# A change to a kernel

A Trainium2 kernel in raw Bass. Each change is traced through the code before it is run; then its result is given, and at the end why.

## The inputs

From the reference program:

~~~python
kernel_name = 'mk_seq_preln_d1_jaxref_r8_f6f91c'
~~~

The reference program's inputs, by name, type and shape:

~~~text
L0_attn_x: float32 [16, 256, 128]
L0_attn_Wd_q_w: float32 [128, 64]
L0_attn_Wd_q_b: float32 [64]
L0_attn_Wu_q_w: float32 [64, 128]
L0_attn_Wu_q_b: float32 [128]
L0_attn_Wq_r_w: float32 [64, 128]
L0_attn_Wq_r_b: float32 [128]
L0_attn_Wk_r_w: float32 [128, 128]
L0_attn_Wk_r_b: float32 [128]
L0_attn_Wd_kv_w: float32 [128, 64]
L0_attn_Wd_kv_b: float32 [64]
L0_attn_Wu_k_w: float32 [64, 128]
L0_attn_Wu_k_b: float32 [128]
L0_attn_Wu_v_w: float32 [64, 128]
L0_attn_Wu_v_b: float32 [128]
L0_attn_Wo_w: float32 [128, 128]
L0_attn_Wo_b: float32 [128]
L0_ffn_gate_w: float32 [128, 24]
L0_ffn_gate_b: float32 [24]
L0_ffn_w1: float32 [24, 128, 512]
L0_ffn_b1: float32 [24, 512]
L0_ffn_w2: float32 [24, 512, 128]
L0_ffn_b2: float32 [24, 128]
~~~

## The kernel

This version passes the check below. Parts that the changes do not touch are left out, as marked.

~~~python
from contextlib import ExitStack
import numpy as np
import concourse.bass as bass
from concourse import mybir
F32 = mybir.dt.float32
BF16 = mybir.dt.bfloat16
U32 = mybir.dt.uint32
I32 = mybir.dt.int32
ALU = mybir.AluOpType
ACT = mybir.ActivationFunctionType
AX = mybir.AxisListType
P = 128
NB, S, D = 16, 256, 128
H, HD = 16, 8
DQ = 64
NE, DF, TOPK = 24, 512, 2
FC = DF // P
QT = S // P
T = NB * S
# ... lines 20 to 25 stand in the diff
SCALE = float(H + 2 * DQ) ** -0.5
EPS = 1e-5
REG = T + P
ROWW = D + 4
TILES = (TOPK * T + NE * (P - 1)) // P
UNROLL, SLOTS = 8, 8
TILES = -(-TILES // UNROLL) * UNROLL
CHUNK = 4
PADR = 16
EARLY = 24
FIRST_LOADS, AHEAD = 2, 4
assert (NB - 4) * S * TOPK - NE * (P - 1) >= EARLY * P and EARLY % UNROLL == 0
FIRST_PLAN, TAKEN, PADDED, PLAN = 13, 16, 20, 35
# ... lines 39 to 61 left out
def by_dimension():
    return np.arange(D).reshape(H, HD).T.reshape(-1)
def by_tile():
    return np.arange(D).reshape(2, 2, NG, HD).transpose(0, 2, 1, 3).reshape(-1)
# ... lines 66 to 94 left out
def build(nc, x_in, w_in, r_in, b2_in, w1_in, w2_in, c_in, rows_in, out):
    with ExitStack() as ctx:
        def sb(name, shape, dt=F32):
            return ctx.enter_context(nc.sbuf_tensor(name, shape, dt))
        def ps(name, shape):
            return ctx.enter_context(nc.psum_tensor(name, shape, F32))
        def sem(name):
            return ctx.enter_context(nc.semaphore(name))
        dispatched = nc.dram_tensor("dispatched", ((NE + 1) * REG, ROWW), F32, kind="Internal").ap()
        weighed_out = nc.dram_tensor("weighed_out", (2, P, S), F32, kind="Internal").ap()
        inverse_out = nc.dram_tensor("inverse_out", (H, S), F32, kind="Internal").ap()
        parts_out = nc.dram_tensor("parts_out", (2, NP, D * S), BF16, kind="Internal").ap()
# ... lines 107 to 125 left out
        rstd1 = sb("rstd1", [P, NT])
        shift1 = sb("shift1", [P, NT])
        xn = sb("xn", [P, QT, D])
        xnT = sb("xnT", [P, S])
        ct = sb("ct", [P, S])
        weighed_sb = sb("weighed_sb", [P, 2, S])
# ... lines 132 to 141 stand in the diff
        outT = sb("outT", [P, S])
        spread = w2[:, :, :, :].rearrange("p e c d -> p (e c d)")[:, 0:2 * H * S].bitcast(BF16).rearrange(
            "p (i z h s) -> p i z h s", i=2, z=2, h=H)
        qrows = [spread[:, i, 0, :, :] for i in range(2)]
        krows = [spread[:, i, 1, :, :] for i in range(2)]
        st2 = sb("st2", [P, QT, 6])
# ... lines 148 to 184 left out
        yo = [pr[i // NG][:, i % NG, 1, 0:D] for i in range(SLOTS)]
        s1 = [ps(f"s1_{i}", [P, QT, S]) for i in range(2)]
        s2 = [ps(f"s2_{i}", [P, QT, S]) for i in range(2)]
        pv = ps("pv", [P, 2, S])
        pa = ps("pa", [P, 512])
        pm = ps("pm", [P, 512])
        pb = ps("pb", [P, 512])
        tps = [pm, pb]
        hps = s2
        yps = s1
        pv_bank = pv[:, :, :].rearrange("p r s -> p (r s)")
        lead_banks = [pa, *(bank[:, :, :].rearrange("p t s -> p (t s)") for bank in s2)]
        next_banks = [*(bank[:, :, :].rearrange("p t s -> p (t s)") for bank in s1), pa]
        def own_columns(i, first, n):
            v = vm[i][:, :, :, :]
# ... lines 200 to 209 stand in the diff
        set_v, set_p, bias_st = sem("set_v"), sem("set_p"), sem("bias_st")
        id_done = sem("id_done")
        pad_st = sem("pad_st")
        s1_full, max_done, split_st, split_done = sem("s1_full"), sem("max_done"), sem("split_st"), sem("split_done")
        weighed_st, nums_in, sums_in, shift_st = sem("weighed_st"), sem("nums_in"), sem("sums_in"), sem("shift_st")
        few_in, inv_out = sem("few_in"), sem("inv_out")
# ... lines 216 to 222 stand in the diff
        s2_full, exp_done, pv_full, norm_st = sem("s2_full"), sem("exp_done"), sem("pv_full"), sem("norm_st")
        ln1_st, rstd1_st, xn_done, xb_done = sem("ln1_st"), sem("rstd1_st"), sem("xn_done"), sem("xb_done")
        xT_full, xT_done, ct_full, ct_done = sem("xT_full"), sem("xT_done"), sem("ct_full"), sem("ct_done")
        r1_full, r1_done, r2_full, r2_done = sem("r1_full"), sem("r1_done"), sem("r2_full"), sem("r2_done")
        turn_st, qk_full, qk_done = sem("turn_st"), sem("qk_full"), sem("qk_done")
        v_full, vst_done, v_done = sem("v_full"), sem("vst_done"), sem("v_done")
        wo_full, x2_done, ln2_st, rstd2_st, xn2_done = sem("wo_full"), sem("x2_done"), sem("ln2_st"), sem("rstd2_st"), sem("xn2_done")
        shift1_st = sem("shift1_st")
        x2T_full, x2T_done, gate_full, sc_done = sem("x2T_full"), sem("x2T_done"), sem("gate_full"), sem("sc_done")
        top_st, chosen_done, rank_full, rank_done = sem("top_st"), sem("chosen_done"), sem("rank_full"), sem("rank_done")
        pos_st, idx_done = sem("pos_st"), sem("idx_done")
        sent = [sem(f"sent{i}") for i in range(2)]
        plan_st, table_full, table_done, pads_out = sem("plan_st"), sem("table_full"), sem("table_done"), sem("pads_out")
        gate_st, gexp_done = sem("gate_st"), sem("gexp_done")
        tile_in = [sem(f"tile_in{i}") for i in range(SLOTS)]
        tile_out = [sem(f"tile_out{i}") for i in range(SLOTS)]
        tT_full, tT_done, ridx_done, w1_done = sem("tT_full"), sem("tT_done"), sem("ridx_done"), sem("w1_done")
        h_full, gelu_done, y_full, y_done = sem("h_full"), sem("gelu_done"), sem("y_full"), sem("y_done")
        back = [sem(f"back{i}") for i in range(NT // CHUNK)]
        inv_all = sem("inv_all")
        weighed, summed, stored = sem("weighed"), sem("summed"), sem("stored")
        final = [sem(f"final{i}") for i in range(2)]
        def wait(eng, s, value):
            if isinstance(value, int) and value <= 0:
                return
            eng.wait_ge(s, value)
        def known_count(eng, value):
            return value if isinstance(value, int) else eng.compute_val(value)
        def wait_apart(eng, s, value):
            if isinstance(value, int):
                wait(eng, s, value)
                return
            value = known_count(eng, value)
            eng.wait_ge(ld_c, 16)
            eng.wait_ge(s, value)
        def pipeline(eng, step):
            for b in range(4):
                step(b, b % 2)
            with eng.Fori(0, (NB - 8) // 2) as i:
                for odd in range(2):
                    step(i * 2 + (4 + odd), odd)
            for b in range(NB - 4, NB):
                step(b, b % 2)
        def tile_pipeline(eng, step):
            turns, early = TILES // UNROLL, EARLY // UNROLL + 1
            for n in range(early * UNROLL):
                step(n // UNROLL, n % UNROLL)
            with eng.Fori(early, turns - 1) as turn:
                for k in range(UNROLL):
                    step(turn, k)
            for k in range(UNROLL + 1):
                step(turns - 1 + k // UNROLL, k % UNROLL)
# ... lines 275 to 279 left out
        class Tile:
            def __init__(self, turn, k, ahead):
                self.n = turn * UNROLL + (k + ahead)
                self.round, self.slot = turn * (UNROLL // SLOTS) + (k + ahead) // SLOTS, (k + ahead) % SLOTS
                self.pair = self.slot % 2
                self.real = not isinstance(self.n, int) or 0 <= self.n < TILES
        def expert_of(eng, tile):
            return eng.value_load(table[0:1, 0, bass.ds(tile.n, 1)], min_val=0, max_val=NE - 1)
        class Held:
            def __init__(self, b):
# ... lines 290 to 303 stand in the diff
            xv = x_in.rearrange("p (t d) -> p t d", t=NT)
            sp.dma_start(x_all[:, 0:QT, :], xv[:, 0:QT, :]).then_inc(ld_x0, 16)
            sp.dma_start(consts[:, C_ID:C_ID + P], c_in[:, C_ID:C_ID + P]).then_inc(ld_id, 16)
            sp.dma_start(wts[:, W_D:W_KR], w_in[:, W_D:W_KR]).then_inc(ld_wd, 16)
            sp.dma_start(x_all[:, QT:2 * QT, :], xv[:, QT:2 * QT, :]).then_inc(ld_x1, 16)
            sp.dma_start(wts[:, W_KR:W_O], w_in[:, W_KR:W_O]).then_inc(ld_w, 16)
# ... lines 310 to 318 left out
            def store_parts(m):
                done, read = known_count(sp, m + 1), known_count(sp, m * SPREAD)
                wait(sp, part3_done, done)
                for half in range(2):
                    wait(sp, spread_in[half], read)
                sp.dma_start(parts_out.rearrange("z i (p s) -> p (z i) s", s=S),
                             qkp[:, :, :, :].rearrange("p z i s -> p (z i) s")).then_inc(stored_parts, 16)
            def spread_rows(m, s, half):
                stores, scored = known_count(sp, (m + 1) * 16), known_count(sp, (m - 2) * H + (half + 1) * HALF)
                wait(sp, stored_parts, stores)
                wait(sp, s2_full, scored)
                q, k = parts_out[0], parts_out[1]
                w = NP * HD
                hs = slice(half * HALF, (half + 1) * HALF)
                fs = slice(half * HALF * S, (half + 1) * HALF * S)
                sp.dma_start(krows[s][0:KR, hs, :],
                             k.rearrange("i (d f) -> (i d) f", d=HD)[:, None, fs].broadcast_to([NP * HD, NP, HALF * S])
                             ).then_inc(spread_in[half], 16)
# ... lines 337 to 346 stand in the diff
                wait(sp, nums_in, read)
                wait(sp, few_in, read)
                sp.dma_start(weighed_out.rearrange("r p s -> p r s"), weighed_sb[:, :, :]).then_inc(weighed_st, 16)
            def weighed_rows():
                return weighed_out.rearrange("r (c i x) s -> (r c i) (x s)", c=NG, i=2)
            def load_few(b):
                stores, stored_inv = known_count(sp, (b + 1) * 16), known_count(sp, b * 16)
# ... lines 354 to 356 left out
            def store_inverse(b):
                done, read = known_count(sp, b + 1), known_count(sp, b * 16)
# ... lines 359 to 361 left out
            def load_weighed(b):
                stores, used = known_count(sp, (b + 1) * 16), known_count(sp, b)
                wait(sp, weighed_st, stores)
                wait(sp, wo_full, used)
                sp.dma_start(outT[:, :], weighed_rows()[:, S:(HD + 1) * S]).then_inc(nums_in, 16)
                wait(sp, inv_out, stores)
                wait(sp, norm_st, used)
                sp.dma_start(sums[:, :], inverse_out[:, None, :].broadcast_to([H, HD, S])).then_inc(sums_in, 16)
# ... lines 370 to 380 stand in the diff
                load_weighed(b - 1)
                for k in range(FIRST_LOADS, AHEAD):
                    load_tile(Tile(0, k, 0))
                store_weighed(b)
            def step(b, s):
                held = Held(b)
                known = isinstance(b, int)
                if known and b == NB - 1:
                    last_step(b, s)
                    return
                if held.lead and not (known and b == 0):
                    spread_rows(b + 1, 1 - s, 1)
# ... lines 393 to 399 stand in the diff
                    e = (b - 2) * (NE // (NB - 4))
                    sp.dma_start(w1[:, bass.ds(e, NE // (NB - 4)), 0:DF], w1v[:, bass.ds(e, NE // (NB - 4)), :]).then_inc(ld_w1, 16)
                if known and b < 2:
# ... lines 403 to 422 stand in the diff
                sp.wait_ge(s2_full, scored)
                sp.dma_start(w2[:, es, :, :], w2v[:, es, :, :]).then_inc(ld_w2, 16)
            def unused_weights(n):
                es = slice(IN_USE + 2 * n, IN_USE + 2 * n + 2)
                sp.dma_start(w2[:, es, :, :], w2v[:, es, :, :]).then_inc(ld_w2, 16)
# ... lines 428 to 431 left out
            def first_tiles():
                sp.wait_ge(table_done, 1)
                for i in range(2):
                    sp.wait_ge(sent[i], QT * TOPK * 16 * (NB - 4) // 2)
                for k in range(FIRST_LOADS):
                    load_tile(Tile(0, k, 0))
            def load_last(b):
                sp.wait_ge(weighed_st, (b + 1) * 16)
                sp.wait_ge(norm_st, b)
                sp.dma_start(sums[:, :], weighed_rows()[:, None, 0:S].broadcast_to([H, HD, S])).then_inc(sums_in, 16)
                sp.wait_ge(wo_full, b)
                sp.dma_start(outT[:, :], weighed_rows()[:, S:(HD + 1) * S]).then_inc(nums_in, 16)
            store_parts(0)
            sp.wait_ge(neg_st, 2)
            for half in range(2):
# ... lines 447 to 456 stand in the diff
                if n == 6:
                    load_last(NB - 1)
                elif n == EARLY:
                    sp.wait_ge(table_done, 2)
                    for i in range(2):
                        sp.wait_ge(sent[i], QT * TOPK * 16 * NB // 2)
                    sp.wait_ge(pads_out, 32)
            def step(turn, k):
# ... lines 465 to 467 left out
                if isinstance(t.n, int):
                    finish_attention(t.n)
                if not isinstance(t.n, int) or t.n >= AHEAD:
# ... lines 471 to 484 left out
        def _(pe):
            def pass1(m, s, h):
                if h % HALF == 0:
                    wait(pe, spread_in[h // HALF], (m + 1) * SPREAD)
                wait(pe, max_done, m * H + (h - 1))
                for t in range(QT):
# ... lines 491 to 506 stand in the diff
                                          qrows[s][0:KR + NP, h, :], start=True, stop=True)
                mm.then_inc(s2_full, 1)
            def weigh(b, s, j, t):
                r, i = divmod(j, 2)
                if j == 0 and t == 0:
                    wait(pe, v_done, b + 1)
                    wait(pe, pv_done, b)
                wait(pe, exp_done, b * H + NG * (j + 1))
                for c in range(NG):
                    mm = nc.tensor.matmul(pv[VW * c:VW * (c + 1), r, :], vm[s][:, t, (r * NG + c) * 2 + i, :],
                                          pr[j % 2][:, c, t, :],
                                          start=(i == 0 and t == 0), stop=(i == 1 and t == QT - 1), skip_group_check=True)
                mm.then_inc(pv_full, 2)
# ... lines 520 to 522 left out
            def x_turned(b, bank):
                wait(pe, xn_done, b + 1)
                if not isinstance(b, int) or b > 1:
                    wait(pe, vst_done, b)
                for t in range(QT):
                    mm = nc.tensor.transpose(bank[:, t * P:(t + 1) * P], xn[:, t, :], ident)
                mm.then_inc(xT_full, 1)
# ... lines 530 to 532 left out
            def rotary(b, turned, full, bank):
                wq = W_U + (1 + turned) * P
                wk = W_KR + turned * P
                nc.tensor.matmul(bank[:, 0:S], wts[:, wq:wq + P], ct[:, :], start=True, stop=True)
                nc.tensor.matmul(bank[:, S:2 * S], wts[:, wk:wk + P], xnT[:, :], start=True, stop=True).then_inc(full, 1)
            def keys(turned, bank):
                wk = W_KR + turned * P
                nc.tensor.matmul(bank[:, S:2 * S], wts[:, wk:wk + P], xnT[:, :], start=True, stop=True)
            def queries(turned, full, bank):
                wq = W_U + (1 + turned) * P
                nc.tensor.matmul(bank[:, 0:S], wts[:, wq:wq + P], ct[:, :], start=True, stop=True).then_inc(full, 1)
            def keep_warm(n, bank):
                for _ in range(n):
                    nc.tensor.matmul(bank[:, 0:S], one16[:, :], one16[:, None, :].broadcast_to([P, S // P, P]), start=True, stop=True)
# ... lines 547 to 549 left out
            def values(b, bank):
                for t in range(QT):
                    mm = nc.tensor.matmul(bank[:, t * P:(t + 1) * P], ct[:, t * P:(t + 1) * P],
                                          wts[:, W_U + 4 * P:W_U + 5 * P], start=True, stop=True)
                mm.then_inc(v_full, 1)
            def project_out(b, bank):
                wait(pe, norm_st, b + 1)
                wait(pe, sc_done, min(b, NB - 2) if isinstance(b, int) else b)
                for t in range(QT):
                    mm = nc.tensor.matmul(bank[:, t * P:(t + 1) * P], outT[:, t * P:(t + 1) * P],
                                          wts[:, W_O:W_O + P], start=True, stop=True)
                mm.then_inc(wo_full, 1)
            def x2_turned(b, s, bank):
                wait(pe, xn2_done, b + 1)
                wait(pe, rank_done, min(b + 1, NB - 1) if isinstance(b, int) else b + 1)
                for t in range(QT):
                    mm = nc.tensor.transpose(bank[:, t * P:(t + 1) * P], pay[s][:, t, 0, 0:D], ident)
                mm.then_inc(x2T_full, 1)
            def gate(b, bank):
                wait(pe, x2T_done, b + 1)
                for t in range(QT):
                    mm = nc.tensor.matmul(bank[:, t * NE:(t + 1) * NE], xn2T[:, t * P:(t + 1) * P],
                                          wts[:, W_G:W_G + NE], start=True, stop=True)
                mm.then_inc(gate_full, 1)
            def rank(b):
                wait(pe, chosen_done, b + 1)
                wait(pe, x2_done, min(b + 2, NB - 2) if isinstance(b, int) else b + 2)
# ... lines 577 to 583 left out
            def turn_plan(planned, bank, free, freed):
                pe.wait_ge(plan_st, planned)
                pe.wait_ge(free, freed)
                for i in range(2):
                    mm = nc.tensor.transpose(bank[0:1, i * P:(i + 1) * P], place_[:, i:i + 1], ident)
                mm.then_inc(table_full, 1)
            def step(b, s):
# ... lines 591 to 603 stand in the diff
                    if q > 0 and g == 1 and held.attend:
                        for t in range(QT):
                            weigh(b, s, q - 1, t)
                    if held.project:
                        if h == 0:
                            wait(pe, r1_done, b + 3)
# ... lines 610 to 632 left out
                        rank(b - 3)
                    if not held.prepare and h in (8, 10, 12):
                        wait(pe, vst_done, NB)
                        keep_warm(2 + 3 * (h - 8) // 2, pb)
                    if not held.project and h in (0, 3, 6) and held.lead:
                        keep_warm(8 - 3 * (h // 6), pb)
# ... lines 639 to 645 stand in the diff
            x_turned(0, pb)
            keep_warm(3, pv[:, 0, :])
            pe.wait_ge(ld_wd, 16)
            compress(0, pb)
            pe.wait_ge(ld_w, 16)
            keys(0, lead_banks[0])
# ... lines 652 to 656 left out
            x_turned(1, pm)
            values(0, pb)
            keep_warm(3, pv[:, 0, :])
            compress(1, pm)
# ... lines 661 to 667 left out
            values(1, pm)
# ... lines 669 to 672 left out
            keep_warm(14, pv[:, 0, :])
            pe.wait_ge(obias_st, 1)
            x_turned(2, pb)
            keep_warm(4, pv[:, 0, :])
            compress(2, pb)
            keep_warm(4, pv[:, 0, :])
            pe.wait_ge(ct_done, 3)
            rotary(2, 0, r1_full, pb)
# ... lines 681 to 694 stand in the diff
            for t in range(QT):
                weigh(last, s, NQ - 1, t)
            rank(last - 2)
            pe.wait_ge(table_done, 1)
            def finish_attention(n):
                if n == 1:
                    pe.wait_ge(rank_done, NB - 1)
                    project_out(last - 1, pa)
                    pe.wait_ge(ld_w2, 16 * 12)
                elif n == 5:
                    x2_turned(last - 1, 1 - s, pa)
                    pe.wait_ge(pv_done, NB)
# ... lines 707 to 716 left out
                elif n == 21:
                    turn_plan(PLAN, pa, rank_done, NB + 1)
                elif n == EARLY - 1:
                    pe.wait_ge(table_done, 2)
                    pe.wait_ge(sc_done, NB)
# ... lines 722 to 724 left out
            def hidden(t):
                wait(pe, tT_done, t.n + 1)
                for c in range(FC):
                    mm = nc.tensor.matmul(hps[t.pair][:, :, :].rearrange("p a s -> p (a s)")[:, c * P:(c + 1) * P],
                                          w1s[t.slot % 4][:, c * P:(c + 1) * P], tT[t.pair], start=True, stop=True)
                mm.then_inc(h_full, 1)
            def result(t, e):
                wait(pe, gelu_done, t.n + 1)
                wait(pe, y_done, t.n - 1)
                for c in range(FC):
                    mm = nc.tensor.matmul(yps[t.pair][:, 0, 0:D], hT[t.pair][:, c, :],
                                          w2[:, bass.ds(e, 1), c, :].rearrange("p o d -> p (o d)"), start=(c == 0), stop=(c == FC - 1))
                mm.then_inc(y_full, 1)
            def tile_step(turn, k):
                after, now, before = Tile(turn, k, 1), Tile(turn, k, 0), Tile(turn, k, -1)
                if isinstance(now.n, int):
# ... lines 741 to 743 left out
                late = isinstance(now.n, int) and now.n == EARLY - 1
# ... lines 745 to 750 left out
                if late:
                    keep_warm(8, pv[:, 0, :])
                    turn_tile(after)
            turn_tile(Tile(0, 0, 0))
            tile_pipeline(pe, tile_step)
        @block.scalar
        def _(act):
            def exponents(b, h):
                if h % NG == 0:
                    wait(act, pv_full, b * H + (h - NG))
# ... lines 761 to 773 stand in the diff
                nc.scalar.copy(qkp[:, :, 0, :], qk[:, :].rearrange("p (z s) -> p z s", z=2)).then_inc(part1_done, 1)
            def second_part(b):
                wait(act, rest_done, b + 1)
                nc.scalar.copy(qkp[:, :, 1, :], rest[:, :].rearrange("p (z s) -> p z s", z=2)).then_inc(part2_done, 1)
            def take_xT(b, bank):
                wait(act, xT_full, b + 1)
                nc.scalar.copy(xnT[:, :], bank[:, 0:S]).then_inc(xT_done, 1)
# ... lines 781 to 783 left out
            def take_weighted(b):
                wait(act, pv_full, (b + 1) * H)
                wait(act, weighed_st, b * 16)
                nc.scalar.copy(weighed_sb[:, :, :], pv[:, :, :]).then_inc(pv_done, 1)
            def take_values(b, bank):
                wait(act, v_full, b + 1)
                wait(act, v_done, b)
                nc.scalar.copy(vst[:, :, :], bank[:, 0:S].rearrange("p (t d) -> p t d", t=QT)).then_inc(vst_done, 1)
            def normalise_x(b, t):
                act.wait_ge(shift1_st, 2 * (b // 3) if isinstance(b, int) else 10)
                wait_apart(act, xT_full, b)
                last = nc.scalar.activation(xn[:, t, :], x_all[:, bass.ds(b * QT + t, 1), :].rearrange("p o d -> p (o d)"),
                                            ACT.Identity, bias=shift1[:, bass.ds(b * QT + t, 1)],
                                            scale=rstd1[:, bass.ds(b * QT + t, 1)])
                if t == QT - 1:
                    last.then_inc(xn_done, 1)
            def normalise_rows(b, s, t):
                if t == 0:
                    wait_apart(act, sent[s], sent_before(b, s))
# ... lines 803 to 805 left out
                if t == QT - 1:
                    last.then_inc(xn2_done, 1)
            def take_x2T(b, bank):
                wait(act, x2T_full, b + 1)
                nc.scalar.copy(xn2T[:, :], bank[:, 0:S]).then_inc(x2T_done, 1)
            def step(b, s):
# ... lines 812 to 820 stand in the diff
                        freed_weights(q)
                    if held.prepare:
                        if h < QT:
                            normalise_x(b + 3, h)
                        elif h == 9:
                            take_xT(b + 3, pb)
                        elif h == 10:
                            take_ct(b + 3, pb)
                    if held.project:
# ... lines 830 to 842 left out
            def freed_weights(j):
                es = slice(8 + j, 13 + j, 4)
                act.wait_ge(s2_full, (NB - 1) * H + NG * (j + 1))
                act.dma_start(w2[:, es, :, :], w2_in.rearrange("p (e c d) -> p e c d", e=NE, c=FC)[:, es, :, :]).then_inc(ld_w2, 16)
            act.wait_ge(ld_id, 16)
            nc.scalar.copy(ident16[:, :], ident).then_inc(id_done, 1)
# ... lines 849 to 852 left out
            take_xT(1, pm)
            take_values(0, pb)
            first_part(0)
            take_ct(1, pm)
            second_part(0)
            first_part(1)
            take_values(1, pm)
            second_part(1)
            take_xT(2, pb)
# ... lines 862 to 868 stand in the diff
            act.wait_ge(ld_c, 16)
            nc.scalar.activation(warm[:, :], consts[:, C_ONE:C_ONE + 1], ACT.Gelu)
            act.wait_ge(table_done, 1)
            def finish_attention(n):
                if n == 3:
                    normalise_rows(last - 1, 1 - s, 0)
# ... lines 875 to 886 left out
            def tile_step(turn, k):
# ... lines 888 to 890 left out
                if isinstance(t.n, int):
# ... lines 892 to 902 left out
            for c in range(NT // CHUNK):
                act.wait_ge(back[c], 16)
                for i in range(CHUNK):
                    t = c * CHUNK + i
                    y = chunk(c)[:, i, 1, :]
                    last = nc.scalar.activation(y, y, ACT.Copy, scale=gates[:, t, 1:2])
# ... lines 909 to 920 stand in the diff
                dve.wait_ge(ln1_st, first + last)
                for t in range(first, last):
                    nc.vector.bn_aggr(mv1[:, t, :], st1[:, t, :]).then_inc(ln1_st, 1)
            def normalise_x(b):
                dve.wait_ge(rstd1_st, 2 * (b + 1))
                wait(dve, xT_full, b)
# ... lines 927 to 1019 left out
            def sum_rows(b):
                wait(dve, pos_st, b * POS + 1)
                nc.vector.tensor_reduce(posf[:, :], ohrk[:, :, :], AX.X, ALU.add).then_inc(pos_st, 1)
# ... lines 1023 to 1042 left out
            def early_counts(h):
                full = rk[(NB - 5) % 2][:, QT, :]
                if h == 0:
                    dve.wait_ge(rank_done, NB - 3)
# ... lines 1047 to 1063 left out
                elif h == 6:
                    bound_place()
                    assert links[0] == FIRST_PLAN
                elif h == 10:
                    dve.wait_ge(table_full, 1)
                    nc.vector.tensor_copy(table[:, :, 0:EARLY], pm[0:1, 0:2 * P].rearrange("p (a s) -> p a s", a=2)[:, :, 0:EARLY]
                                          ).then_inc(table_done, 1)
                elif h == 13:
                    dve.wait_ge(table_done, 1)
                    dve.wait_ge(ld_b2, 32)
                    dve.wait_ge(ld_w1, 16 * (NB - 4))
# ... lines 1075 to 1085 left out
            def sum_places():
                link(nc.vector.tensor_reduce(place_[:, 2:4], past[:, :, :], AX.X, ALU.add))
# ... lines 1088 to 1095 left out
            def step(b, s):
                held = Held(b)
                for h in range(H):
                    q, g = divmod(h, NG)
                    if isinstance(b, int) and b == NB - 1:
                        early_counts(h)
# ... lines 1102 to 1110 stand in the diff
                        elif h == 4:
                            take_qk(b + 2, pb)
                    if held.prepare and h == 14:
                        take_rotary(b + 3, r1_full, turn1, C_COS, r1_done, True, pb)
                    if held.weigh and h == 10:
                        invert_sums(b - 1)
# ... lines 1117 to 1184 left out
            dve.wait_ge(ld_r, 16)
            dve.wait_ge(obias_full, 1)
            nc.vector.tensor_tensor(brow[:, R_O:R_O + D], pb[:, 0:D], brow[:, R_O:R_O + D], ALU.add).then_inc(obias_st, 1)
            leave(1)
            normalise_x(2)
            third_part(1)
# ... lines 1191 to 1203 stand in the diff
            best_experts(last - 2)
            expert_numbers(last - 2)
            mark(last - 2)
            mark_tokens(last - 2)
            def invert_part(b, i):
                dve.wait_ge(sums_in, (b + 1) * 16)
                half = sums[:, i * S // 2:(i + 1) * S // 2]
                nc.vector.reciprocal(half, half).then_inc(inv_all, 1)
            def pad_places():
                after = rk[s][:, QT, :]
                dve.wait_ge(rank_done, NB + 1)
                link(nc.vector.tensor_tensor(own_ends[:, :, :], after[:, None, :].broadcast_to([P, 2, NE]),
                                             consts[:, C_OWN:C_OWN + 2 * NE].rearrange("p (i e) -> p i e", i=2), ALU.mult))
                link(nc.vector.tensor_reduce(firsts[:, 0, :], own_ends[:, :, :], AX.X, ALU.add))
# ... lines 1218 to 1307 left out
            def tile_step(turn, k):
# ... lines 1309 to 1315 left out
                if isinstance(before.n, int):
                    finish_attention(before.n + 1)
            dve.wait_ge(pv_full, NB * H)
# ... lines 1319 to 1342 left out
        def _(pool):
# ... lines 1344 to 1356 left out
            def deviation_x(first, last, before, shifted):
                pool.wait_ge(ln1_st, 2 * last)
                deviation(mv1[:, first:last, 1], ve1[:, first:last], rstd1[:, first:last], rstd1_st, before)
                if shifted is None:
                    return
                nc.gpsimd.tensor_tensor(shift1[:, first:last], mv1[:, first:last, 0], powers[:, 2, 0:last - first], ALU.mult).then_inc(shift1_st, 1)
# ... lines 1363 to 1371 stand in the diff
                nc.gpsimd.tensor_tensor(mrest[:, :, :], x, xp[:, :, 0, :], ALU.subtract).then_inc(split_st, 1)
                nc.gpsimd.tensor_tensor(xp[:, :, 1, :], x, xp[:, :, 0, :], ALU.subtract).then_inc(split_st, 1)
                wait(pool, split_st, n * 3 + 3)
                nc.gpsimd.tensor_tensor(xp[:, :, 2, :], mrest[:, :, :], xp[:, :, 1, :], ALU.subtract).then_inc(split_done, 1)
            def leave(b):
                wait(pool, part1_done, b + 1)
# ... lines 1378 to 1380 left out
            def add_out_bias(b):
                wait_apart(pool, xn_done, b + 1)
                xs = x_all[:, bass.ds(b * QT, QT), :]
                nc.gpsimd.tensor_tensor(xs, xs, brow[:, None, R_O:R_O + D].broadcast_to([P, QT, D]), ALU.add).then_inc(xb_done, 1)
            def add_biases(b):
                wait(pool, r1_done, b + 1)
                nc.gpsimd.tensor_tensor(turn1[:, :], turn1[:, :], biasqk[:, :, :].rearrange("p i s -> p (i s)"),
                                        ALU.add).then_inc(turn_st, 1)
# ... lines 1389 to 1396 left out
            def give_values(b, s):
                wait_apart(pool, vst_done, b + 1)
                wait_apart(pool, pv_full, (b - 1) * H)
                nc.gpsimd.tensor_copy(own_columns(s, 1, HD),
                                      vst[:, :, :].rearrange("p t (n i d) -> p (t n) i d", n=H // 2, i=2)).then_inc(v_done, 1)
# ... lines 1402 to 1421 left out
            def make_padding():
                pool.wait_ge(part2_done, NB)
                pool.wait_ge(part3_done, NB)
                nc.gpsimd.memset(padt, 0.0).then_inc(pad_st, 1)
                pool.wait_ge(pad_st, 1)
                nc.gpsimd.tensor_copy(padt[:, :, D].bitcast(U32),
                                      consts[:, C_PAD:C_PAD + 1].broadcast_to([P, PADR])).then_inc(pad_st, 1)
# ... lines 1429 to 1456 stand in the diff
                    add_biases(b + 3)
                if isinstance(b, int) and b == NB - 1:
                    make_padding()
            def minus_one(i, half):
                hs = slice(half * HALF, (half + 1) * HALF)
                nc.gpsimd.memset(spread[64:96, i, 1, hs, :].rearrange("p h s -> p (h s)"), -1.0).then_inc(neg_st, 1)
# ... lines 1463 to 1474 left out
            add_biases(0)
# ... lines 1476 to 1479 left out
            add_biases(1)
            pool.wait_ge(set_v, 8)
            give_values(0, 0)
            pool.wait_ge(v_done, 1)
            minus_one(1, 1)
            pool.wait_ge(neg_st, 4)
            deviation_x(3 * QT, 4 * QT, 6, 0)
# ... lines 1487 to 1495 stand in the diff
            send(last - 3, 1 - s, 1)
            send(last - 2, s, 0)
            deviation_rows(last - 1)
            send(last - 2, s, 1)
            def finish_attention(n):
# ... lines 1501 to 1510 left out
            def tile_step(turn, k):
# ... lines 1512 to 1514 left out
                if isinstance(t.n, int):
# ... lines 1516 to 1525 left out
def kernel(**inputs):
    import concourse.bacc as bacc
    from concourse.bass_utils import run_bass_kernel_spmd
    a = {k.split("_", 1)[1]: np.ascontiguousarray(v) for k, v in inputs.items()}
    x = a["attn_x"].reshape(NT, P, D).transpose(1, 0, 2).reshape(P, NT * D)
    def turned(w):
# ... lines 1532 to 1536 left out
    upper = np.concatenate([heads(a["attn_Wu_q_w"]), heads(a["attn_Wq_r_w"]), heads(turned(a["attn_Wq_r_w"]))], 1)
    lower = np.concatenate([heads(a["attn_Wu_k_w"]), a["attn_Wu_v_w"][:, by_tile()]], 1)
    b1 = a["ffn_b1"].reshape(NE, FC, P).transpose(2, 0, 1).reshape(P, NE * FC)
    weights = np.concatenate([
        a["attn_Wd_q_w"], a["attn_Wd_kv_w"], col(np.concatenate([a["attn_Wd_q_b"], a["attn_Wd_kv_b"]])),
        col(heads(a["attn_Wu_q_b"])), col(heads(a["attn_Wq_r_b"])), col(heads(turned(a["attn_Wq_r_b"]))),
        col(heads(a["attn_Wu_k_b"])), col(heads(a["attn_Wk_r_b"])), col(heads(turned(a["attn_Wk_r_b"]))), col(a["attn_Wu_v_b"][by_tile()]),
        heads(a["attn_Wk_r_w"]), heads(turned(a["attn_Wk_r_w"])), np.pad(upper, ((0, DQ), (0, 0))), np.pad(lower, ((DQ, 0), (0, 0))),
# ... lines 1545 to 1557 left out
    return got.reshape(P, NT, D).transpose(1, 0, 2).reshape(NB, S, D)
~~~

## The check

Each version is built for the chip and then run in the instruction-level simulator with its race detector on. The run must end, and the outputs must be finite and agree with the reference within bounds. A version can fail by a data race, a semaphore race, a deadlock, NaN or inf, wrong values, a read of memory that it has not written, or a refusal by the build. The simulator fills memory that was never written with NaN and refuses most reads of bytes that still belong to an earlier tile.

## Change 1, to the kernel above

~~~diff
--- before.py
+++ after.py
@@ -20,6 +20,9 @@
 NT = T // P
 NG = 4
 NQ = H // NG
+NH = 2
+HALF = H // NH
+LEAD = 14
 NP = 3
 VW = 32
 KR = NP * NP * HD
@@ -132,10 +135,10 @@
         qkp = sb("qkp", [P, 2, NP, S], BF16)
         vst = sb("vst", [P, QT, D])
         vm = [sb(f"vm{i}", [P, QT, H, VW]) for i in range(2)]
-        mx = [sb(f"mx{i}", [P, QT, NG]) for i in range(2)]
-        mrest = sb("mrest", [P, QT, NG])
-        mxp = [sb(f"mxp{i}", [P, QT, NP, NG], BF16) for i in range(2)]
-        mrow = [sb(f"mrow{i}", [NP * NG, S], BF16) for i in range(2)]
+        mx = [sb(f"mx{i}", [P, QT, HALF]) for i in range(NH)]
+        mrest = sb("mrest", [P, QT, HALF])
+        mxp = [sb(f"mxp{i}", [P, QT, NP, HALF], BF16) for i in range(NH)]
+        mrow = [sb(f"mrow{i}", [NP * HALF, S], BF16) for i in range(NH)]
         pr = [sb(f"pr{i}", [P, NG, QT, S]) for i in range(2)]
         few = sb("few", [P, H * S // P])
         sums = sb("sums", [P, S])
@@ -200,10 +203,9 @@
             return bass.AP(tensor=v.tensor, offset=v.offset + first,
                            ap=[v.ap[0], [2 * VW, QT * H // 2], [VW + VW // 2, 2], [1, n]])
         ident = consts[:, C_ID:C_ID + P]
-        mturn = pm[0:NP * NG, 0:S]
+        mturn = pm[0:NP * HALF, 0:S]
         IN_USE = 2 * H * S // DF
         SPREAD = 16 * (NP + 1)
-        HALF = H // 2
         ld_x0, ld_x1, ld_x2, ld_id, ld_t, ld_c, ld_wd, ld_w, ld_wo, ld_x, ld_r, ld_w1, ld_b2, ld_w2 = (sem(n) for n in (
             "ld_x0", "ld_x1", "ld_x2", "ld_id", "ld_t", "ld_c", "ld_wd", "ld_w", "ld_wo", "ld_x", "ld_r", "ld_w1", "ld_b2", "ld_w2"))
         lead_st = sem("lead_st")
@@ -216,7 +218,7 @@
         obias_full, obias_st = sem("obias_full"), sem("obias_st")
         mt_full, mt_done = sem("mt_full"), sem("mt_done")
         inv_st, pv_done = sem("inv_st"), sem("pv_done")
-        max_in = [sem(f"max_in{j}") for j in range(NQ)]
+        max_in = [sem(f"max_in{j}") for j in range(NH)]
         part1_done, rest_done, part2_done, part3_done = sem("part1_done"), sem("rest_done"), sem("part2_done"), sem("part3_done")
         stored_parts, neg_st = sem("stored_parts"), sem("neg_st")
         spread_in = [sem(f"spread_in{i}") for i in range(2)]
@@ -290,14 +292,11 @@
                 known = isinstance(b, int)
                 self.attend, self.lead, self.project, self.prepare = (not known or b + i < NB for i in range(4))
                 self.weigh, self.mix, self.route, self.send = (not known or 0 <= b - i < NB for i in (1, 2, 3, 4))
-        def leading(b, s, q):
-            return (b, s, q + 3) if q < 1 else (b + 1, 1 - s, q - 1)
-        def turning(b, s, q):
-            return (b, s, q + 2) if q < 2 else (b + 1, 1 - s, q - 2)
-        def leads(held, q):
-            return held.attend if q < 1 else held.lead
-        def turns(held, q):
-            return held.attend if q < 2 else held.lead
+        def leading(b, s, h):
+            return (b, s, h + LEAD) if h < H - LEAD else (b + 1, 1 - s, h + LEAD - H)
+        def leads(held, h):
+            return held.attend if h < H - LEAD else held.lead
+        TURN_SECOND, TURN_FIRST = 3, 11
         block = ctx.enter_context(nc.Block())
         @block.sync
         def _(sp):
@@ -337,10 +336,10 @@
                 for i in range(NP):
                     sp.dma_start(qrows[s][w * i:w * (i + 1), hs, :],
                                  q.rearrange("i (d f) -> d i f", d=HD)[:, :, fs]).then_inc(spread_in[half], 16)
-            def add_maxima(m, s, j):
-                turned = known_count(sp, m * NQ + (j + 1))
+            def add_maxima(m, s, half):
+                turned = known_count(sp, m * NH + (half + 1))
                 wait(sp, mt_done, turned)
-                sp.dma_start(qrows[s][KR:KR + NP, NG * j:NG * j + NG, :], mrow[j % 2][:, :]).then_inc(max_in[j], 16)
+                sp.dma_start(qrows[s][KR:KR + NP, half * HALF:(half + 1) * HALF, :], mrow[half][:, :]).then_inc(max_in[half], 16)
             def store_weighed(b):
                 done, read = known_count(sp, b + 1), known_count(sp, b * 16)
                 wait(sp, pv_done, done)
@@ -370,11 +369,10 @@
             def last_step(b, s):
                 second_weights(slice(0, 2), b * H)
                 store_weighed(b - 1)
-                add_maxima(b, s, 2)
+                add_maxima(b, s, 1)
                 load_few(b - 1)
                 second_weights(slice(2, 4), b * H)
                 second_weights(slice(4, 6), b * H)
-                add_maxima(b, s, 3)
                 second_weights(slice(6, 8), b * H)
                 store_inverse(b - 1)
                 first_tiles()
@@ -393,7 +391,7 @@
                 if held.weigh:
                     store_weighed(b - 1)
                 if held.attend:
-                    add_maxima(*turning(b, s, 0))
+                    add_maxima(b, s, 1)
                 if held.weigh:
                     load_few(b - 1)
                 if held.project and not (known and b < 2):
@@ -403,20 +401,16 @@
                     e = slice(b * NE // 2, (b + 1) * NE // 2)
                     sp.dma_start(w1[:, e, DF:DF + D], b2_in.partition_broadcast(P).rearrange("p (e d) -> p e d", e=NE)[:, e, :]
                                  ).then_inc(ld_b2, 16)
-                if held.attend:
-                    add_maxima(*turning(b, s, 1))
                 if held.weigh:
                     store_inverse(b - 1)
                 if held.project:
                     store_parts(b + 2)
                 if held.lead:
-                    add_maxima(*turning(b, s, 2))
+                    add_maxima(b + 1, 1 - s, 0)
+                if held.project:
+                    spread_rows(b + 2, s, 0)
                 if held.weigh:
                     load_weighed(b - 1)
-                if held.project:
-                    spread_rows(b + 2, s, 0)
-                if held.lead:
-                    add_maxima(*turning(b, s, 3))
                 if known and b < 3:
                     unused_weights(b + 1)
             def second_weights(es, scored):
@@ -447,10 +441,9 @@
                 spread_rows(0, 0, half)
             unused_weights(0)
             store_parts(1)
-            add_maxima(0, 0, 0)
             sp.wait_ge(neg_st, 4)
             spread_rows(1, 1, 0)
-            add_maxima(0, 0, 1)
+            add_maxima(0, 0, 0)
             spread_rows(1, 1, 1)
             pipeline(sp, step)
             def finish_attention(n):
@@ -491,16 +484,16 @@
                     mm = nc.tensor.matmul(s1[h % 2][:, t, :], qrows[s][0:KR, h, t * P:(t + 1) * P],
                                           krows[s][0:KR, h, :], start=True, stop=True)
                 mm.then_inc(s1_full, 1)
-            def turn_max(m, s, j):
-                wait(pe, split_done, m * NQ + (j + 1))
-                wait(pe, mt_done, m * NQ + j)
+            def turn_max(m, half):
+                wait(pe, split_done, m * NH + (half + 1))
+                wait(pe, mt_done, m * NH + half)
                 for t in range(QT):
-                    mm = nc.tensor.matmul(mturn[:, t * P:(t + 1) * P], mxp[j % 2][:, t, :, :].rearrange("p i g -> p (i g)"),
+                    mm = nc.tensor.matmul(mturn[:, t * P:(t + 1) * P], mxp[half][:, t, :, :].rearrange("p i g -> p (i g)"),
                                           ident16[:, :], start=True, stop=True)
                 mm.then_inc(mt_full, 1)
             def pass2(b, s, h):
-                if h % NG == 0:
-                    wait(pe, max_in[h // NG], (b + 1) * 16)
+                if h % HALF == 0:
+                    wait(pe, max_in[h // HALF], (b + 1) * 16)
                 wait(pe, exp_done, b * H + (h - 1))
                 for t in range(QT):
                     mm = nc.tensor.matmul(s2[h % 2][:, t, :], krows[s][0:KR + NP, h, t * P:(t + 1) * P],
@@ -591,13 +584,14 @@
                 held = Held(b)
                 for h in range(H):
                     q, g = divmod(h, NG)
-                    if leads(held, q):
-                        m, ms, j = leading(b, s, q)
-                        pass1(m, ms, NG * j + g)
+                    if leads(held, h):
+                        pass1(*leading(b, s, h))
                     if held.attend:
                         pass2(b, s, h)
-                    if g == 2 and turns(held, q):
-                        turn_max(*turning(b, s, q))
+                    if h == TURN_SECOND and held.attend:
+                        turn_max(b, 1)
+                    if h == TURN_FIRST and held.lead:
+                        turn_max(b + 1, 0)
                     if h == 1 and held.weigh:
                         for t in range(QT):
                             weigh(b - 1, 1 - s, NQ - 1, t)
@@ -639,7 +633,7 @@
                     if not held.lead and q > 0:
                         keep_warm(2, pb)
                     if isinstance(b, int) and b == NB - 1 and h == 9:
-                        turn_plan(FIRST_PLAN, mturn, mt_done, NB * NQ)
+                        turn_plan(FIRST_PLAN, mturn, mt_done, NB * NH)
             pe.wait_ge(set_v, 1)
             keep_warm(18, pv[:, 0, :])
             pe.wait_ge(ld_id, 16)
@@ -681,14 +675,11 @@
             pe.wait_ge(set_v, 9)
             pe.wait_ge(id_done, 1)
             pe.wait_ge(r2_done, 2)
-            for h in range(NG):
+            for h in range(LEAD):
                 pass1(0, 0, h)
                 keep_warm(3, pv[:, 0, :])
-            for j in range(2):
-                for g in range(NG):
-                    pass1(0, 0, NG * (j + 1) + g)
-                    keep_warm(3, pv[:, 0, :])
-                turn_max(0, 0, j)
+                if h == HALF + 2:
+                    turn_max(0, 0)
             pe.wait_ge(qk_done, 2)
             pipeline(pe, step)
             last, s = NB - 1, (NB - 1) % 2
@@ -761,13 +752,10 @@
                 wait(act, s2_full, b * H + (h + 1))
                 nc.scalar.activation(pr[h // NG % 2][:, h % NG, :, :], s2[h % 2][:, :, :], ACT.Exp,
                                      scale=SCALE).then_inc(exp_done, 1)
-            def take_maxima(m, j):
-                wait(act, mt_full, m * NQ + (j + 1))
-                if j < 2:
-                    wait(act, max_in[j + 2], m * 16)
-                else:
-                    wait(act, max_in[j - 2], (m + 1) * 16)
-                nc.scalar.copy(mrow[j % 2][:, :], mturn).then_inc(mt_done, 1)
+            def take_maxima(m, half):
+                wait(act, mt_full, m * NH + (half + 1))
+                wait(act, max_in[half], m * 16)
+                nc.scalar.copy(mrow[half][:, :], mturn).then_inc(mt_done, 1)
             def first_part(b):
                 wait(act, qk_done, b + 1)
                 wait(act, stored_parts, b * 16)
@@ -812,9 +800,10 @@
                 held = Held(b)
                 for h in range(H):
                     q, g = divmod(h, NG)
-                    if g == 3 and turns(held, q):
-                        m, _, j = turning(b, s, q)
-                        take_maxima(m, j)
+                    if h == TURN_SECOND + 1 and held.attend:
+                        take_maxima(b, 1)
+                    if h == TURN_FIRST + 1 and held.lead:
+                        take_maxima(b + 1, 0)
                     if held.attend:
                         exponents(b, h)
                     if g == 3 and isinstance(b, int) and b == NB - 1:
@@ -862,7 +851,6 @@
             take_ct(2, pb)
             act.wait_ge(ld_wo, 16)
             take_maxima(0, 0)
-            take_maxima(0, 1)
             pipeline(act, step)
             last, s = NB - 1, (NB - 1) % 2
             take_weighted(last)
@@ -909,12 +897,12 @@
                 last.then_inc(weighed, 1)
         @block.vector
         def _(dve):
-            def maximum(m, s, j, g):
-                h = NG * j + g
+            def maximum(m, s, h):
+                half, g = divmod(h, HALF)
                 wait(dve, s1_full, m * H + (h + 1))
                 if g == 0:
-                    wait(dve, split_done, m * NQ + (j - 1))
-                nc.vector.tensor_reduce(mx[j % 2][:, :, g], s1[h % 2][:, :, :], AX.X, ALU.max).then_inc(max_done, 1)
+                    wait(dve, split_done, m * NH + (half - 1))
+                nc.vector.tensor_reduce(mx[half][:, :, g], s1[h % 2][:, :, :], AX.X, ALU.max).then_inc(max_done, 1)
             def stats_x(first, last):
                 for t in range(first, last):
                     nc.vector.bn_stats(st1[:, t, :], x_all[:, t, :]).then_inc(ln1_st, 1)
@@ -1102,9 +1090,8 @@
                     if isinstance(b, int) and b < 4 and h in (2, 5, 8):
                         m = 4 + 3 * b + h // 3
                         stats_x(m * QT, (m + 1) * QT)
-                    if leads(held, q):
-                        m, ms, j = leading(b, s, q)
-                        maximum(m, ms, j, g)
+                    if leads(held, h):
+                        maximum(*leading(b, s, h))
                     if held.project:
                         if h == 1:
                             take_rotary(b + 2, r2_full, turn2, C_SIN, r2_done, False, pb)
@@ -1191,13 +1178,12 @@
             dve.wait_ge(ld_c, 16)
             nc.vector.tensor_copy(tri16[:, :], consts[:, C_TRI:C_TRI + P]).then_inc(set_v, 1)
             nc.vector.tensor_copy(rk[1][:, QT, :], consts[:, C_BASE:C_BASE + NE]).then_inc(rank_done, 1)
-            for g in range(NG):
-                maximum(0, 0, 0, g)
+            for h in range(HALF):
+                maximum(0, 0, h)
             take_rotary(2, r1_full, turn1, C_COS, r1_done, True, pb)
             dve.wait_ge(ld_x, 32)
-            for j in range(1, NQ - 1):
-                for g in range(NG):
-                    maximum(0, 0, j, g)
+            for h in range(HALF, LEAD):
+                maximum(0, 0, h)
             pipeline(dve, step)
             last, s = NB - 1, (NB - 1) % 2
             best_scores(last - 2)
@@ -1363,9 +1349,9 @@
                 pool.wait_ge(rstd1_st, before + 2)
                 pool.wait_ge(shift1_st, shifted + 1)
                 nc.gpsimd.tensor_tensor(shift1[:, first:last], shift1[:, first:last], rstd1[:, first:last], ALU.mult).then_inc(shift1_st, 1)
-            def split_maxima(m, j):
-                x, xp, n = mx[j % 2][:, :, :], mxp[j % 2], m * NQ + j
-                wait_apart(pool, max_done, m * H + NG * (j + 1))
+            def split_maxima(m, half):
+                x, xp, n = mx[half][:, :, :], mxp[half], m * NH + half
+                wait_apart(pool, max_done, m * H + HALF * (half + 1))
                 wait_apart(pool, mt_full, n - 1)
                 nc.gpsimd.tensor_copy(xp[:, :, 0, :], x).then_inc(split_st, 1)
                 wait(pool, split_st, n * 3 + 1)
@@ -1429,28 +1415,25 @@
             def step(b, s):
                 held = Held(b)
                 if held.attend:
-                    split_maxima(*turning(b, s, 0)[::2])
+                    split_maxima(b, 1)
                 if held.project:
                     sum_turns(b + 2)
                 if held.lead:
                     give_values(b + 1, 1 - s)
                 if held.send:
                     send(b - 4, s, 1)
-                if held.attend:
-                    split_maxima(*turning(b, s, 1)[::2])
                 if held.project:
                     leave(b + 2)
-                    add_out_bias(b + 2)
-                if held.lead:
-                    split_maxima(*turning(b, s, 2)[::2])
                 if held.mix:
                     deviation_rows(b - 2)
                 if held.project:
                     third_part(b + 2)
+                if held.lead:
+                    split_maxima(b + 1, 0)
+                if held.project:
+                    add_out_bias(b + 2)
                 if isinstance(b, int) and b < 4:
                     deviation_x((4 + 3 * b) * QT, (7 + 3 * b) * QT, 8 + 2 * b, 2 + 2 * b)
-                if held.lead:
-                    split_maxima(*turning(b, s, 3)[::2])
                 if held.route:
                     send(b - 3, 1 - s, 0)
                 if held.prepare:
@@ -1487,9 +1470,8 @@
             pool.wait_ge(obias_st, 1)
             for m in range(2):
                 add_out_bias(m)
+            add_biases(2)
             split_maxima(0, 0)
-            add_biases(2)
-            split_maxima(0, 1)
             pool.wait_ge(ld_x, 32)
             pipeline(pool, step)
             last, s = NB - 1, (NB - 1) % 2
~~~

### Trace

1. Hunks in order.
- Constants: NH=2, HALF=8, LEAD=14. HALF becomes global.
- Buffers: `mx`, `mrest`, `mxp` widen from 4 to 8 heads; `mrow` from 12 to 24 rows.
- `mturn` becomes `pm[0:24, 0:256]`; the local HALF goes.
- `max_in`: four semaphores become two.
- Helpers: `leading`/`leads` go by head; `turning`/`turns` are replaced by TURN_SECOND=3 and TURN_FIRST=11.
- SP: `add_maxima` by half, `last_step`, step order, prologue.
- PE: `turn_max`, `pass2` wait, step, `turn_plan` threshold, prologue.
- ACT: `take_maxima` at h=4 and h=12, one prologue call.
- DVE: `maximum` by half, step, prologue.
- Pool: `split_maxima` by half, step order, prologue.

2. Shapes and space. `mx` grows 64 to 128 B, `mrest` 32 to 64, `mxp` 96 to 192; `mrow` stays at 2 x 512 B. Growth is 192 B per partition, small. `mxp[half][:, t, :, :]` flattened (i g) gives 24 stationary columns, so the output is 24 partitions x 128 columns, twice, inside one 2 KiB bank. `start=True` on the second transpose clears bits, not data, and nothing accumulates.

3. Row order into `qrows`. Row i*8+g of `mrow` goes to `qrows[s][KR:KR+NP, half*8:(half+1)*8, :]`, shape [3,8,256], walked i, head, s: 24 x 256 on both sides. Destination partitions are 72..74, and partition is dim 0. The values match head for head.

4. Head schedule. `leading(b,s,0)` = (b,s,14), h=1 gives 15, h=2 gives (b+1,1-s,0), h=15 gives (b+1,1-s,13). The prologue does 0..13 of m=0. Step 0 continues at 14, and step 15 stops after h=1 because `held.lead` is false. DVE uses the same function, so `s1_full` m*16+h+1 and `max_done` counts line up. `pass1(b+1,..,0)` waits for `max_done` (b+1)*16-1, which is head 14 of b, the previous user of `s1[0]`.

5. Is `mx[half]` overwritten before Pool reads it? `maximum` at g==0 waits for `split_done` m*2+half-1. For m=5, half 0 that is 9: split (4,0) has n=8 and gives count 9. Half 1 waits for 10, split (4,1). Closed by `wait(dve, split_done, m * NH + (half - 1))`.

6. Is `mxp[half]` rewritten too early? Pool waits for `mt_full` n-1. The prior user of that half is n-2, whose turn brings the count to n-1. `split_st` keeps three increments per split, so n*3+1 and n*3+3 hold. `mrest` is private to Pool, and the same two waits order its rewrite after the previous split's read and its read after the write.

7. `pm` between PE and ACT. `turn_max` waits for `mt_done` m*2+half, meaning every earlier copy is out; ACT waits for `mt_full` m*2+half+1. The bank is never touched by both. In the prologue `pm` held `values(1, pm)`; `x_turned(2, pb)` waits for `vst_done` 2 before `turn_max(0, 0)` on the same in-order queue. `turn_plan` waits for `mt_done` 32 = 16*2, reached at ACT h=4 of the last step, before PE h=9.

8. `mrow[half]` against its DMA. `take_maxima` waits for `max_in[half]` m*16, so the prior store has landed in full. The next `add_maxima` on that semaphore waits for `mt_done` behind it, so two DMAs never share it in flight. The Trainium skill (DMA page) warns that two in-flight DMAs on one semaphore can fill a count early; this chain excludes that.

9. Rows 72..74 of `qrows[s]` against `pass2` of m-2. `turn_max(m, half)` is issued after those matmuls, and the TensorE page says MATMULs complete in program order. `mt_full` and then `mt_done` therefore cover them. New data is guarded by `pass2`'s wait on `max_in[h // HALF]` at h=0 and h=8. Both threshold and index match.

10. Prologue deadlock? PE reaches h=10, then waits for `split_done` 1. Pool first runs `add_biases(2)`, needing `r1_done` 3 from DVE's `take_rotary(2, ...)` after maxima 0..7. PE issued `rotary(2, 0, r1_full, pb)` before any `pass1`, and DVE's head 8 wait is `split_done` 0, skipped. `ld_x` stood ahead of maxima 4..11 before, and is now ahead of 8..13. SP's `spread_rows(0,0,half)` for both halves precedes `add_maxima(0,0,0)`, so head 8 has its rows. No cycle.

11. First half-turn in a middle step, b=6. PE at h=3 wants `split_done` 14. Pool's first item is `split_maxima(6,1)`, waiting for `max_done` 112, from heads 14 and 15 at h=0,1. `mt_full` n-1=12 is long met. ACT copies at h=4, and SP sends after `store_weighed(5)`, whose data come from PE h=1's `weigh`. PE's `pass2` at h=8 then has `max_in[1]` 112. `load_few(5)` follows, feeding DVE's `invert_sums` at h=10. No wait points backwards.

12. Second half-turn, b=6. Pool must pass `sum_turns(8)`, `give_values(7)`, `send(2)`, `leave(8)`, `deviation_rows(4)` and `third_part(8)` before `split_maxima(7,0)`, while PE is held at h=11. Could one of those need engine work at h>=12? `take_qk(b+2)` is DVE h=4. PE has issued `pass1` and `pass2` for h=11, so ACT and DVE can run through h=11. The exact heads of `second_part` and the LN2 statistics stand in omitted lines. The old order had `leave` before a split needed at h=10, so `first_part` is at ACT h<=10; the others were bounded only by h=14. The printed `take_xT` at 9 and `take_ct` at 10 fit a project phase finished earlier, but no printed line settles it. This remains a residual risk, not a finding.

13. SP tail. `store_inverse(5)` needs DVE h=10, which needs `pass1(7,..,8)`, which needs `spread_in[1]` 512 = 8*64, issued at the head of step 6. `store_parts(8)` needs `spread_in` 512 on both halves, also issued. `add_maxima(7,..,0)` comes next, then `spread_rows(8,0,0)` waiting for `s2_full` 104, passed. `load_weighed(5)` comes last; its rows are for the following step. The swap is harmless.

14. Pool's moved items. `add_out_bias(b+2)` waits for `xn_done` b+3, met by the previous step's `normalise_x`. `deviation_x` still follows in the same step, now after the split, so it cannot delay the split.

15. Last step. `second_weights` writes experts 0..7, which is i=0 of `spread`; b=15 uses i=1, and `s2_full` 240 frees i=0. `freed_weights(j)` writes experts 8+j and 12+j, heads 4j..4j+3, after `pass2` of those heads. `add_maxima(15,1,1)` wrote heads 8..15 before `pass2` head 8 through `max_in[1]` 256, so it cannot overlap j=2 or j=3. `first_tiles` needs `table_done` 1 from DVE h=10, and no maxima store stands behind it.

16. Weighing. Every buffer reuse, threshold and row order closes. The riskiest new access is the 24-row `mrow[half]` overwrite, closed by `wait(act, max_in[half], m * 16)`. The only open matter is step 12's placement of unseen work relative to h=11, which would show as a deadlock. The forecast is a pass.

Verdict before the run: it passes the check (chance of passing: 84 in 100).

### Result

The version failed with a data race.

~~~text
RaceCondition: Single-core race (core 0)
READ(shift1) without proper synchronization with prior op WRITE(shift1) which is Pool instruction #49, but this READ is only synchronized with Pool instructions through #44.
Prior Instruction I-11329 :  PL TensorTensor wait:S[shift1_st]>=3 out=[dt.float32@shift1_set+8:[[32, 128], [1, 6]]] in=[dt.float32@shift1_set+8:[[32, 128], [1, 6]], dt.float32@rstd1_set+8:[[32, 128], [1, 6]]] op=AluOpType.mult  update:S[shift1_st]++1
Current Instruction I-5912 : ACT Activation wait:S[xT_full]>=4 out=[dt.float32@xn_set:[[256, 128], [1, 128]]] in=[dt.float32@x_all_set+1024:[[4096, 128], [1, 128]], dt.float32@shift1_set+8:[[32, 128], [1, 1]], dt.float32@rstd1_set+8:[[32, 128], [1, 1]], 0] func=ActivationFunctionType.Identity 
~~~

## Trying a fix

The read is `normalise_x(4, 0)` on ACT: column 8 of `shift1`, with `xT_full` at 4. The unordered write, Pool #49, is the last multiply of step 0's `deviation_x(8, 14, 8, 2)`, which raises `shift1_st` from 3 to 4. ACT's wait asks only for 2 * (4 // 3) = 2, a count the prologue already gave. Before the change, `split_maxima` of quarter 3 followed `deviation_x`, and its copy at ACT h=15 supplied the order; now the step's last split precedes `deviation_x`, so ACT knows Pool only through #44. Batches 4 to 6 need 4, and batch 3 needs 2. Therefore 2 * ((b + 2) // 3) supplies the missing order for batches 4 and 5 together. Moving `deviation_x` forward instead would delay the half-turn at h=11. The register branch already waits for all 10.

~~~diff
--- before.py
+++ after.py
@@ -779,5 +779,5 @@
                 nc.scalar.copy(vst[:, :, :], bank[:, 0:S].rearrange("p (t d) -> p t d", t=QT)).then_inc(vst_done, 1)
             def normalise_x(b, t):
-                act.wait_ge(shift1_st, 2 * (b // 3) if isinstance(b, int) else 10)
+                act.wait_ge(shift1_st, 2 * ((b + 2) // 3) if isinstance(b, int) else 10)
                 wait_apart(act, xT_full, b)
                 last = nc.scalar.activation(xn[:, t, :], x_all[:, bass.ds(b * QT + t, 1), :].rearrange("p o d -> p (o d)"),
~~~

Known batches 3, 4, 5, 6 and 15 now wait for 2, 4, 4, 4 and 10, exactly the counts that their groups produce; `rstd1` is covered too, since the final multiply waits for it. Step 0's `deviation_x` needs no ACT work of step 1 in the printed lines, so a deadlock is unlikely. The residual risk is a later fault that this race hid, chiefly the h=11 turn behind `deviation_rows`. Chance of passing: 83 in 100.

The patched version passed the check.

The run confirms that the longer wait closes the race and that no deadlock stood behind it, so the risk named in the forecast did not appear; the patched version was not run on a chip. The patch cures the fault: ACT waits for the multiplies that wrote the columns it reads. It gives up only an overlap that was unsafe, and keeps the whole change. The words above on a missing order for batches 4 and 5 together are too wide: only batch 4 lacked it. `normalise_x(5, 0)` runs in step 2, after ACT's `take_maxima(1, 1)` at h=4 of step 1, which follows Pool's first split of step 1 through PE and with it step 0's `deviation_x`. For batch 5 the new threshold only states an order that already held.

## Why change 1 failed

The rule comes from the message: a read must be synchronised with the prior write. The weak wait predates the change. A chip is exposed too (not run): the Trainium skill's architecture page calls unsynced concurrent access to the same memory a real hazard, and ACT could take an unfinished bias.

The trace in hindsight. Step 14 went wrong. It said `deviation_x` "still follows in the same step, now after the split, so it cannot delay the split". That tests the move for deadlock only. It never asked who reads `shift1`, or whether a reader had relied on the split coming after `deviation_x`. Setting the threshold in `normalise_x` beside the counts passed in `8 + 2 * b, 2 + 2 * b`, for each `normalise_x(b + 3, h)` at `h < QT`, exposes the gap.

Step 16's claim that every threshold closes is therefore false, and so is its statement that step 12 was the only open matter. The deadlock that step 12 left open did not occur in the patched version. Step 1 also reduced Pool's hunk to "step order" without listing the removed split after `deviation_x`. The recounted `max_in`, `mt_done` and `spread_in` figures hold.

To carry over. When a change moves or removes a handshake between engines, list the writes on the producer that used to precede it, and check that each consumer still waits for those writes, by its own semaphore threshold or by another chain of waits, because the old handshake may have covered a threshold that was too low.
